# A change to a kernel

A Trainium2 kernel in raw Bass for eight cores. Each change is traced through the code before it is run; then its result is given, and at the end why.

## The inputs

From the reference program:

~~~python
kernel_name = 'mk_macaron_d1_jaxref_1024_c2f859'
def setup_inputs(seed: int = 0):
    np.random.seed(seed)
    _w = jnp.asarray
    def _L0_attn_setup():
        import jax, jax.numpy as jnp
        import numpy as np
        D_MODEL = 1024
        key = jax.random.key(seed)
        kx, kq, kk, kv = jax.random.split(key, 4)
        B, T, D = (4, 2048, D_MODEL)
        bound = np.sqrt(6.0 / D) / np.sqrt(3.0)
        x = jax.random.normal(kx, (B, T, D), dtype=jnp.float32)
        w_q = jax.random.uniform(kq, (D, D), jnp.float32, -bound, bound)
        w_k = jax.random.uniform(kk, (D, D), jnp.float32, -bound, bound)
        w_v = jax.random.uniform(kv, (D, D), jnp.float32, -bound, bound)
        return {'x': x, 'w_q': w_q, 'w_k': w_k, 'w_v': w_v}
    _L0_attn_in = _L0_attn_setup()
    def _L0_ffn_setup():
        import jax, jax.numpy as jnp
        import numpy as np
        EPS = 1e-05
        def _quantize(W):
            gamma = jnp.mean(jnp.abs(W))
            return jnp.clip(jnp.round(W / (gamma + EPS)), -1.0, 1.0)
        key = jax.random.key(seed)
        k_x, k_w1, k_b1, k_w2, k_b2 = jax.random.split(key, 5)
        n_embd = 1024
        d_ff = 4 * n_embd
        B, S = (4, 4096)
        bound1 = 1.0 / np.sqrt(n_embd)
        bound2 = 1.0 / np.sqrt(d_ff)
        x = jax.random.normal(k_x, (B, S, n_embd), dtype=jnp.float32)
        W1 = jax.random.uniform(k_w1, (d_ff, n_embd), jnp.float32, -bound1, bound1)
        b1 = jax.random.uniform(k_b1, (d_ff,), jnp.float32, -bound1, bound1)
        W2 = jax.random.uniform(k_w2, (n_embd, d_ff), jnp.float32, -bound2, bound2)
        b2 = jax.random.uniform(k_b2, (n_embd,), jnp.float32, -bound2, bound2)
        return {'x': x, 'W1': W1, 'b1': b1, 'W2': W2, 'b2': b2}
    _L0_ffn_in = _L0_ffn_setup()
    _d = {
        "L0_attn_x": _L0_attn_in["x"],
        "L0_attn_w_q": _L0_attn_in["w_q"],
        "L0_attn_w_k": _L0_attn_in["w_k"],
        "L0_attn_w_v": _L0_attn_in["w_v"],
        "L0_ffn_W1": _L0_ffn_in["W1"],
        "L0_ffn_b1": _L0_ffn_in["b1"],
        "L0_ffn_W2": _L0_ffn_in["W2"],
        "L0_ffn_b2": _L0_ffn_in["b2"],
    }
    _x0 = _d["L0_attn_x"]
    _d["L0_attn_x"] = jax.random.normal(jax.random.fold_in(jax.random.key(seed), 1), (16, 2048, 1024), dtype=_x0.dtype)
    del _x0
    return _d
~~~

## The kernel

This version passes the check below. Parts that the changes do not touch are left out, as marked.

~~~python
import numpy as np
import ml_dtypes
from contextlib import ExitStack
import concourse.bass as bass
import concourse.mybir as mybir
from concourse.bass_utils import run_bass_kernel_spmd
F32 = mybir.dt.float32
BF16 = mybir.dt.bfloat16
F16 = mybir.dt.float16
FP8 = mybir.dt.float8e4
ALU = mybir.AluOpType
ACTF = mybir.ActivationFunctionType
AX = mybir.AxisListType.X
D = 1024
DC = D // 128
T = 2048
NSEQ = 2
F = 4096
FC = F // 128
FS = F // 512
UT = 4
# ... lines 22 to 39 left out
    QUERIES + "S0 A2 V1 B1 S1 V2 A3 V3 B2 S2 V4 V5 B3 S3 V6 T0 V7 T1 R0 O0 T2 O1 T3 O2 X0 O3",
    QUERIES + "S0 A2 V1 B1 V2 S1 V3 A3 V4 B2 S2 V5 V6 B3 S3 T0 V7 T1 R0 O0 T2 O1 T3 O2 X0 O3",
# ... lines 42 to 49 stand in the diff
BANK = {"A11": ("A", (0, 2)), "S1": ("Y", (0, 1)), "A12": ("A", (1, 3)), "S2": ("A", (0, 2)),
        "S3": ("A", (0, 2)), "A22": ("A", (0, 2)), "S4": ("Y", (0, 1))}
# ... lines 52 to 54 left out
SEQ = [("P1", 0), ("P2", 0), ("P2", 1), ("P6", 0), ("P5", 0), ("P7", 0)]
for _q in range(1, FS):
    SEQ += [("P1", _q)] + ([("P2", _q + 1)] if _q + 1 < FS else [])
    SEQ += [("P4", _q - 1), ("P6", _q), ("P3", _q - 1), ("P5", _q), ("P7", _q)]
# ... lines 59 to 65 stand in the diff
LN_AT = {}
for _i in range(4):
    _k = BLOCKS.index(("C11", 2 * _i))
# ... lines 69 to 73 left out
class Ring:
# ... lines 75 to 77 left out
    def take(self):
        b = self.p
        self.p = (b + 1) % len(self.c)
        self.c[b] += 1
        return b, self.c[b]
# ... lines 83 to 85 left out
    def skip(self, m):
        for _ in range(m):
            self.take()
# ... lines 89 to 93 left out
def products(A, Y):
    at = {}
# ... lines 96 to 102 left out
def build_program():
# ... lines 104 to 109 left out
    wv = nc.dram_tensor("wv", [2, 128, DC, 512], F32, kind="ExternalInput").ap()
    b1r = nc.dram_tensor("b1r", [128, FC], F32, kind="ExternalInput").ap()
    b2r = nc.dram_tensor("b2r", [128, D], F32, kind="ExternalInput").ap()
    idm = nc.dram_tensor("id128", [128, 128], BF16, kind="ExternalInput").ap()
# ... lines 114 to 120 stand in the diff
    wv_d = nc.dram_tensor("wv_d", [2, 128, DC, 512], BF16, kind="Internal").ap()
    ctx = ExitStack()
# ... lines 123 to 125 left out
    big_bf = big.bitcast(BF16)
    big_h = big.bitcast(F16)
    big_f8 = big.bitcast(FP8)
# ... lines 129 to 140 left out
    V0, K0, AV0, XB0, X1 = 0, 4 * 4096, 8 * 4096, 10 * 4096, 11 * 2048
# ... lines 142 to 145 left out
    def AV_(h, ci, lo, hi):
        o = AV0 + h * 4096 + ci * 512
        return big_bf[:, o + lo:o + hi]
    rg = SB("rg", [128, 20480], FP8)
    rg_h = rg.bitcast(F16)
    tsum = rg_h[:, 0:3072].rearrange("p (k e) -> p k e", k=3)
# ... lines 152 to 157 stand in the diff
    def W2Q_(s):
        return rg[:, 0:8192] if s == 0 else big_f8[:, (12 + s) * 8192:(13 + s) * 8192]
    def W2_(fc, k):
        o = k * 4096 + fc % 8 * 512
# ... lines 162 to 165 left out
    def W2S_(r, fc):
        o = (13 + r) * 8192 + fc * 512
        return big_f8[:, o:o + 512]
    def WV_(c, h, ci):
        if c == 0:
            o = V0 + (1 + h) * 4096
# ... lines 172 to 177 stand in the diff
    def X_(c, i):
        if c % 2 == 0:
# ... lines 180 to 183 left out
    hb_t = hb[:, :].rearrange("p (f t) -> p f t", f=FC)
    def A_(i, j, pair):
        t = 2 * pair + i
        return hb_t[:, j * 16:(j + 1) * 16, t * 128:(t + 1) * 128]
# ... lines 188 to 193 stand in the diff
    def h_(fc, lo, hi):
        return hb[:, fc * 512 + lo:fc * 512 + hi]
# ... lines 196 to 204 left out
    xa = SB("xa", [128, 4096], F16)
    xa_bf = xa.bitcast(BF16)
    XT = (xa, big_h[:, XB0:XB0 + 4096])
# ... lines 208 to 212 left out
    xm = SB("xm", [128, D], BF16)
    xm_h = xm.bitcast(F16)
    ym = SB("ym", [128, D], BF16)
    ym_h = ym.bitcast(F16)
    b2h = SB("b2h", [128, D], F32)
    junk = b2h.bitcast(BF16)
    id_sb = SB("id_sb", [128, 128], BF16)
# ... lines 220 to 236 left out
        return ctx.enter_context(nc.psum_tensor(name, [128, 512], F32))
    pA = [PS(f"pA{i}") for i in range(4)]
# ... lines 239 to 244 stand in the diff
    freeA = [SEM(f"freeA{i}") for i in range(4)]
    fullY = [SEM(f"fullY{i}") for i in range(2)]
    freeY = [SEM(f"freeY{i}") for i in range(2)]
    fullT = [SEM(f"fullT{i}") for i in range(2)]
    freeT = [SEM(f"freeT{i}") for i in range(2)]
    dC = SEM("dC")
# ... lines 251 to 253 left out
    dF = [SEM(f"dF{i}") for i in range(21)]
    dW1 = [[SEM(f"dW1{i}_{g}") for g in range(4)] for i in range(2)]
# ... lines 256 to 263 stand in the diff
    v_h = SEM("v_h")
    dS1 = [SEM(f"dS1{i}") for i in range(3)]
    dGQ = SEM("dGQ")
    dGK = [SEM(f"dGK{i}") for i in range(2)]
    dT = [SEM(f"dT{i}") for i in range(2)]
    dGV = SEM("dGV")
    dB = SEM("dB")
    dTB = SEM("dTB")
    dW2 = [SEM(f"dW2{i}") for i in range(3)]
    g_t = SEM("g_t")
# ... lines 274 to 279 left out
    s_q = SEM("s_q")
# ... lines 281 to 284 left out
    v_xm = SEM("v_xm")
# ... lines 286 to 294 left out
    def ln_index():
        at, n = {}, 0
        at["LN1", 0] = n
        n += UT
        for kind, c in ORDER:
# ... lines 300 to 315 left out
    LN = ln_index()
    def steps(c):
        text = STEPS[place(c)] if c + 1 < NU else LAST
        return [(w[0], int(w[1])) for w in text.split()]
    def next_norm(c):
# ... lines 321 to 365 stand in the diff
            for j in range(16):
                if j == 6:
# ... lines 368 to 373 left out
            for j in range(16):
                e.wait_ge(s_q, j + 1)
                if j % 4:
                    load_w2(k, SLOT[k])
# ... lines 378 to 391 stand in the diff
                                in_=W2B_(j, k, piece)).then_inc(dB, 16)
# ... lines 393 to 399 stand in the diff
            if n >= len(ENTRIES):
                return
            what, k = ENTRIES[n]
            s = 13 + n % 3
            if what == "P":
                e.dma_start(out=big_f8[:, s * 8192:(s + 1) * 8192], in_=w2s[k]).then_inc(dW2[n % 3], 16)
            else:
# ... lines 407 to 425 stand in the diff
                return
            at = products(A, Y)
            norm = hooks(kind, c)
            for name, q in SEQ:
                n = pass_of(kind, c) * FS + q + 2
                if name in PIECE_END:
                    b, u = at[name, q]
# ... lines 433 to 438 stand in the diff
            which, cc = next_norm(c)
            for kind, n in steps(c):
                if kind == "Q":
                    A.take()
# ... lines 443 to 487 left out
        for kind, c in ORDER:
            if kind == "AT":
                attention(c)
            else:
# ... lines 492 to 508 stand in the diff
            return ps[:, 0:w].rearrange("p (b i) -> p b i", i=32)
        def gamma(mat):
            b, u = open_bank(Y, freeY)
# ... lines 512 to 518 left out
        def product_a():
            e.wait_ge(dGQ, 16)
            state["a"] = []
            for n in range(16):
# ... lines 523 to 528 stand in the diff
                                 start=(dc == 0), stop=(dc == DC - 1))
# ... lines 530 to 536 stand in the diff
                    e.wait_ge(s_q, fc // 2 + 1)
                w = W1S_(fc // 4 % 3, fc // 2 % 2)
                b, u = open_bank(A, freeA)
                for ci in range(DC):
# ... lines 541 to 543 left out
                m.then_inc(fullA[b], 1)
                if fc == FC - 3:
                    gamma(1)
        def product1(name, q, at, kind, c):
            b, u = at[name, q]
            n = pass_of(kind, c) * FS + q
            free, full, ps = (freeY, fullY, pY) if name in ("P5", "P3") else (freeA, fullA, pA)
            x, need = {"P1": (xt_(kind, 0, 0), 0), "P2": (xt_(kind, 0, 1), 0), "P6": (ts_(1), 2),
                       "P5": (ts_(0), 1), "P7": (xt_(kind, 1, 0), 3), "P3": (xt_(kind, 1, 1), 0),
                       "P4": (ts_(2), 4)}[name]
# ... lines 554 to 560 stand in the diff
                for ci in range(4):
                    o = W1_AT[name] * 1024 + ci * 256 + s * 128
                    m = e.matmul(ps[b][:, s * 256:(s + 1) * 256].rearrange("p (b i) -> p b i", i=32),
                                 W1P_(n % 2)[:, o:o + 128], x[:, :, ci, :],
# ... lines 565 to 567 left out
        def ffn1(kind, c):
# ... lines 569 to 571 left out
            at = products(A, Y)
            transposed("LN1" if kind == "FA" else "LN3", c)
            for name, q in SEQ:
                if name == "F":
                    for p in (FS // 2 - 2, FS // 2 - 1):
                        b, u = at["P4", p]
                        e.wait_ge(freeA[b], u)
                    e.wait_ge(v_h, 3 * FS * pass_of(kind, c) + H_HALF)
# ... lines 580 to 582 left out
        def h_ready(fc):
            if fc >= FC - 4:
                e.wait_ge(freeA[fc % 4], state["h"][fc % 4])
        def ffn2(kind, c):
            if kind == "FA" and c == 0:
                state["h"] = [A.used(b) for b in range(4)]
                banks = []
                for i in range(UT):
                    ring, free, full, ps = ((A, freeA, fullA, pA), (A, freeA, fullA, pA),
# ... lines 592 to 595 left out
                order = [(fc, i) for fc in range(FC // 2) for i in range(UT)]
                order += [(fc, i) for i in range(UT) for fc in range(FC // 2, FC)]
                for fc, i in order:
                    if fc % 2 == 0 and i == 0:
                        e.wait_ge(s_q, 16 + fc // 2 + 1)
                    if i == 0:
                        h_ready(fc)
                    for dh in range(2):
                        ps, full = banks[2 * i + dh]
                        m = e.matmul(ps[:], h_(fc, i * 128, (i + 1) * 128),
                                     W2_(fc, dh),
# ... lines 607 to 612 stand in the diff
                    if (q, pair) != (0, 0):
                        product2(kind, c, q, pair)
            state["ff2"] += 1
        def product2(kind, c, q, pair):
            name = PRODUCTS[q]
            m0 = state["ff2"]
            sums = {"S1": (1, 2), "S3": (3, 4), "S2": (5, 6), "S4": (7, 8)}
            ring, free, full, ps = {"A": (A, freeA, fullA, pA), "Y": (Y, freeY, fullY, pY)}[BANK[name][0]]
# ... lines 621 to 626 left out
            if name in sums:
                e.wait_ge(v_s, 8 * m0 + sums[name][pair])
# ... lines 629 to 638 left out
        def attention(c):
# ... lines 640 to 643 left out
            def queries(co):
                if co % 4 == 0 and c == 0:
                    for b, u in state["a"][co // 4 * DC + 4:(co // 4 + 1) * DC]:
                        e.wait_ge(freeA[b], u)
# ... lines 648 to 651 left out
                m.then_inc(fullA[b], 1)
                exp_at["Q", co] = (b, u)
            def scores(i):
                for ch in range(p + 1):
# ... lines 656 to 658 left out
                    for ci in range(DC):
                        if i == 0 and ch == 0:
                            qb, qu = exp_at["Q", ci]
                            e.wait_ge(freeA[qb], qu)
# ... lines 663 to 667 left out
                    m.then_inc(fullA[b], 1)
# ... lines 669 to 681 left out
            def p_transposes(i):
                nj = p * 4 + i + 1
                for j0 in range(0, nj, 8):
                    b, u = open_bank(R, freeT)
                    for j in range(j0, min(j0 + 8, nj)):
                        if j % 4 == 0:
                            eb, eu = exp_at[i, j // 4]
                            e.wait_ge(freeA[eb], eu)
                        m = e.transpose(pTb[b][:, (j - j0) * 128:(j - j0 + 1) * 128],
                                        P_(i, j * 128, (j + 1) * 128), id_sb[:])
                    m.then_inc(fullT[b], 1)
                    pt_at[i, j0 // 8] = (b, u)
            def outputs(i):
                nj = p * 4 + i + 1
                ring, free, full, ps = ((A, freeA, fullA, pA), (Y, freeY, fullY, pY))[i % 2]
# ... lines 697 to 701 left out
                for j in range(nj):
                    if j % 8 == 0:
                        tb, tu = pt_at[i, j // 8]
                        e.wait_ge(freeT[tb], tu)
                    for dh, b in ((0, b0), (1, b1)):
                        m = e.matmul(ps[b][:], PT_(i, j * 128, (j + 1) * 128),
# ... lines 708 to 714 stand in the diff
                elif kind == "S":
                    scores(n)
                elif kind == "V":
                    values(n)
                elif kind == "T":
                    p_transposes(n)
# ... lines 721 to 726 stand in the diff
                attention(c)
# ... lines 728 to 732 left out
    def vector_prog(e):
        A, Y, R = Ring(4), Ring(2), Ring(2)
        state = {"ff2": 0, "y_of": {}, "thr": 0, "cm": 0, "rows": 0, "b2": 0}
        def stats_first(which, c, i):
# ... lines 737 to 743 left out
            if n >= 4:
                e.wait_ge(v_xm, n - 3)
# ... lines 746 to 753 left out
        def stats(which, c, i):
            stats_first(which, c, i)
            stats_second(which, c, i)
        def norm(which, c, i):
            scaled(which, c, i)
# ... lines 759 to 783 stand in the diff
            e.tensor_tensor(ts_(1), xt_(kind, 1, 1), ts_(0), ALU.subtract).then_inc(v_t, 1)
            e.tensor_tensor(xt_(kind, 1, 0), xt_(kind, 1, 1), xt_(kind, 1, 0), ALU.subtract).then_inc(v_t, 1)
            e.wait_ge(v_t, n + 2)
            e.tensor_tensor(ts_(2), xt_(kind, 0, 1), ts_(1), ALU.subtract).then_inc(v_t, 1)
        def key_tiles(c):
            wait_turned(e, "LN2", c)
            keys = big_bf[:, K0:K0 + DC * T].rearrange("p (c t) -> p c t", c=DC)
            for i in range(UT):
                o = place(c) * 512 + i * 128
# ... lines 793 to 798 stand in the diff
            e.reduce_sum(gs[:, mat:mat + 1], pY[b][:, 0:16], axis=AX).then_inc(freeY[b], 1)
            e.wait_ge(freeY[b], u)
            e.tensor_scalar(gm[:, mat:mat + 1], gs[:, mat:mat + 1], 1.0 / (D * F), EPS_Q,
                            ALU.mult, ALU.add).then_inc(v_thr, 1)
# ... lines 803 to 805 left out
        def rounded(mat, j):
            e.tensor_scalar(w_slot(mat, j), w_slot(mat, j), inv[:, mat:mat + 1], MAGIC,
                            ALU.mult, ALU.add).then_inc(v_rnd, 1)
        def sum_abs(k):
            sem, count = w_sem(1, k)
            e.wait_ge(sem, count)
            e.reduce_sum(gp[:, 1, k:k + 1], w_slot(1, k), axis=AX, apply_absolute_value=True
                         ).then_inc(v_abs, 1)
        def ffn1(kind, c):
# ... lines 815 to 820 left out
            if kind == "FA" and c == 0:
                for j in range(3):
                    rounded(0, j)
                for fc in range(FC):
# ... lines 825 to 832 left out
                    e.wait_ge(fullA[b], u)
                    e.tensor_scalar(h_(fc, 0, 512), pA[b][:], b1_sb[:, fc:fc + 1], 0.0, ALU.add, ALU.max
                                    ).then_inc(freeA[b], 1)
# ... lines 836 to 841 left out
            at = products(A, Y)
            done = 3 * FS * pass_of(kind, c)
            def block(name, q, extra, f_half, t_half, ready):
                nonlocal done
                b, u = at[name, q]
                free, full, ps = (freeY, fullY, pY) if name in ("P5", "P3") else (freeA, fullA, pA)
                e.wait_ge(full[b], u)
                xb, xu = at[ready, q]
                e.wait_ge(freeA[xb], xu)
# ... lines 851 to 868 left out
        def ffn2(kind, c):
            if kind == "FA" and c == 0:
                for j in range(2, 16):
                    rounded(1, j)
                for i in range(UT):
                    ring, free, full, ps = ((A, freeA, fullA, pA), (A, freeA, fullA, pA),
# ... lines 875 to 877 left out
                    for dh in range(2):
                        b, u = ring.take()
                        e.wait_ge(full[b], u)
                        xt = X_(c, i)[:, dh * 512:(dh + 1) * 512]
# ... lines 882 to 889 stand in the diff
            last = {}
            def add(name, pair):
                i, k = BLOCK[name]
                ring, free, full, ps = {"A": (A, freeA, fullA, pA), "Y": (Y, freeY, fullY, pY)}[BANK[name][0]]
# ... lines 894 to 898 left out
                e.wait_ge(full[b], u)
# ... lines 900 to 907 stand in the diff
                e.tensor_tensor(s3[:, pair], A_(1, 0, pair), A_(1, 1, pair), ALU.add).then_inc(v_s, 1)
            for pair in range(2):
                e.wait_ge(v_s, m0 + pair + 1)
                e.tensor_tensor(A_(1, 0, pair), A_(0, 0, pair), A_(1, 0, pair), ALU.subtract).then_inc(v_s, 1)
            for pair in range(2):
                e.wait_ge(g_b2, b2_index(kind, c, 2 * pair + 1))
                add("A11", pair)
                e.wait_ge(v_s, m0 + 4)
                e.tensor_tensor(A_(0, 0, pair), s3[:, pair], A_(0, 0, pair), ALU.subtract).then_inc(v_s, 1)
# ... lines 917 to 922 left out
            for pair in range(2):
                add("A12", pair)
                e.wait_ge(v_s, m0 + 5 + pair)
                e.tensor_tensor(A_(0, 1, pair), A_(0, 1, pair), A_(0, 0, pair), ALU.subtract).then_inc(v_s, 1)
# ... lines 927 to 937 left out
        def attention(c):
# ... lines 939 to 941 left out
            def queries(co):
                b, u = A.take()
                e.wait_ge(fullA[b], u)
                e.tensor_copy(Q_(co, 0, 512), pA[b][:]).then_inc(freeA[b], 1)
            def maxima(i):
# ... lines 947 to 950 left out
                for ch in range(p + 1):
                    b, u = A.take()
                    banks[i, ch] = (b, u)
                    e.wait_ge(fullA[b], u)
# ... lines 955 to 959 left out
            def probabilities(i):
# ... lines 961 to 964 left out
                for j0 in range(0, nj, 8):
                    b, u = R.take()
                    w = min(8, nj - j0) * 128
                    e.wait_ge(fullT[b], u)
                    e.tensor_copy(PT_(i, j0 * 128, j0 * 128 + w), pTb[b][:, 0:w]).then_inc(freeT[b], 1)
            def outputs(i):
                r = c * UT + i
                b, u = banks[i, p]
                e.wait_ge(freeA[b], u)
# ... lines 974 to 979 left out
                ring, free, full, ps = ((A, freeA, fullA, pA), (Y, freeY, fullY, pY))[i % 2]
# ... lines 981 to 991 left out
            for kind, n in steps(c):
# ... lines 993 to 1002 left out
                elif kind == "A":
                    stats(which, cc, n)
                elif kind == "B":
# ... lines 1006 to 1018 stand in the diff
                attention(c)
# ... lines 1020 to 1028 stand in the diff
            if k == "AT" and cc + 1 < NU:
                seq.append(("FA", cc + 1))
            if k == "FA" and cc > 0:
                seq.append(("FB", cc - 1))
        seq.append(("FB", NU - 1))
        return seq.index((kind, c)) * UT + i + 1
    def scalar_prog(e):
        A, Y = Ring(4), Ring(2)
        state = {"abs": 0, "rows": 0}
# ... lines 1038 to 1047 left out
        def sum_abs(mat, j):
            sem, count = w_sem(mat, j)
            e.wait_ge(sem, count)
            if state["abs"] > 0:
                e.wait_ge(s_abs, state["abs"])
            e.activation(junk[:, :], w_slot(mat, j), ACTF.Abs, accum_out=gp[:, mat, j:j + 1]).then_inc(s_abs, 1)
            state["abs"] += 1
        def quantize(mat, j):
            e.wait_ge(v_rnd, 16 * mat + j + 1)
            if mat == 0:
                src = w_slot(mat, j)
                fs = j // 2
# ... lines 1060 to 1067 stand in the diff
                if j >= 4:
                    e.wait_ge(s_q, 16 + j - 3)
            e.activation(dst, src, ACTF.Sign, bias=mag_ap, saturate=False).then_inc(s_q, 1)
        def ffn1(kind, c):
# ... lines 1072 to 1085 left out
            at = products(A, Y)
            def kept(name, q, dst, f_half, func):
                b, u = at[name, q]
                e.wait_ge(fullA[b], u)
                for s in range(2):
                    fc = 4 * q + 2 * f_half + s
# ... lines 1092 to 1098 stand in the diff
                        b, u = at["P2", q - 1]
                        e.wait_ge(freeA[b], u)
# ... lines 1101 to 1115 left out
        def ffn2(kind, c):
            if kind == "FA" and c == 0:
                for j in range(16):
                    quantize(1, j)
# ... lines 1120 to 1127 stand in the diff
            A.more(A_USES)
            Y.more(Y_USES)
        def attention(c):
            p = place(c)
            which, cc = next_norm(c)
            def exponentials(i):
# ... lines 1134 to 1136 left out
                for ch in range(p + 1):
                    b, u = A.take()
                    w = 512 if ch < p else (i + 1) * 128
                    e.activation(P_(i, ch * 512, ch * 512 + w), pA[b][:, 0:w], ACTF.Exp,
                                 bias=negb[:, i:i + 1], accum_out=rs[:, i, ch:ch + 1]
                                 ).then_inc(freeA[b], 1)
# ... lines 1143 to 1146 left out
            for kind, n in steps(c):
# ... lines 1148 to 1153 left out
                elif kind == "O":
                    (A, Y)[n % 2].skip(2)
# ... lines 1156 to 1171 stand in the diff
                            in_=wv_d[h].rearrange("p c d -> p (c d)")).then_inc(dAV[h], 16)
        for dst, src in ((id_sb, idm), (mask_sb, mask), (ones_sb, onesf), (b1_sb, b1r)):
            e.dma_start(out=dst[:], in_=src).then_inc(dC, 16)
# ... lines 1175 to 1180 left out
        for kind, c in ORDER:
# ... lines 1182 to 1188 left out
    def gpsimd_prog(e):
        def add_b2(which, c):
            for i in range(UT):
                e.wait_ge(v_xm, LN[which, c] + i + 1)
# ... lines 1193 to 1240 stand in the diff
                add_b2("LN1", c + 1)
            elif kind == "AT":
                add_b2("LN3", c)
# ... lines 1244 to 1290 left out
~~~

## The check

Each version is built for the chip and then run in the instruction-level simulator with its race detector on. The run must end, and the outputs must be finite and agree with the reference within bounds. A version can fail by a data race, a semaphore race, a deadlock, NaN or inf, wrong values, a read of memory that it has not written, or a refusal by the build. The simulator fills memory that was never written with NaN and refuses most reads of bytes that still belong to an earlier tile. The race detector takes semaphore waits and drains, with what follows from them, as order. Queue order serves between TensorE's matmuls and transposes, except in the row-tile case below; on another engine it does not order a compute instruction's write after an earlier compute instruction's read, whatever the distance. It also counts as data races, when nothing orders them, two engines on one PSUM bank and 32-partition quadrant, reads included; two matmuls from different row tiles of one tiling mode into one bank and quadrant; and two Pool instructions in which different Q7 cores both read or both write the same 16 partitions, the cores being counted from each operand's start partition. A wait on an engine's compute instruction covers its earlier compute instructions. Most reads of SBUF or PSUM bytes last written under another tensor's name are refused, padding included.

## Change 1, to the kernel above

~~~diff
--- before.py
+++ after.py
@@ -42,8 +42,9 @@
 )
 LAST = ("Q0 Q1 Q2 Q3 Q4 Q5 Q6 Q7 V0 S0 V1 V2 S1 V3 V4 S2 V5 V6 S3 T0 V7 T1 "
         "O0 A0 T2 B0 O1 A1 T3 B1 O2 A2 B2 O3 A3 B3 R0 X0")
-SLOT = [13, 14, 15, 12] + list(range(12))
-W1_SLOT = {j: j // 4 * 3 + j % 4 - 1 for j in range(16) if j % 4}
+FREED = [11] + list(range(11))
+SLOT = [13, 14, 15, 12] + FREED
+W1_SLOT = {j: FREED[j // 4 * 3 + j % 4 - 1] for j in range(16) if j % 4}
 MAGIC = 1.5 * 2 ** 23
 DVE_SUMS = (3, 7, 11, 15)
 PRODUCTS = ("A11", "S1", "A12", "S2", "S3", "A22", "S4")
@@ -59,7 +60,6 @@
 SEQ += [("F", 0), ("P4", FS - 1), ("P3", FS - 1)]
 PIECES = (("P1",), ("P2",), ("P6", "P5", "P7"), ("P3", "P4"))
 PIECE_END = {"P1": 0, "P2": 1, "P7": 2, "P3": 3}
-PIECE_AT = (0, 1, 2, 5, 7)
 W1_AT = {"P1": 0, "P2": 1, "P6": 2, "P5": 3, "P7": 4, "P3": 5, "P4": 6}
 BLOCKS = [({"P1": "C11", "P7": "C22", "P3": "C12"}[n], q) for n, q in SEQ if n in ("P1", "P7", "P3")]
 H_HALF = 1 + max(k for k, (n, q) in enumerate(BLOCKS) if q < FS // 2)
@@ -114,7 +114,8 @@
     onesf = nc.dram_tensor("onesf", [128, 128], F32, kind="ExternalInput").ap()
     mask = nc.dram_tensor("mask", [128, 128], BF16, kind="ExternalInput").ap()
     out = nc.dram_tensor("out", [NSEQ * T, D], F32, kind="ExternalOutput").ap()
-    w1q = nc.dram_tensor("w1q", [FS, 128, 7 * 1024], FP8, kind="Internal").ap()
+    w1b = nc.dram_tensor("w1b", [FS, 128, 4096], FP8, kind="Internal").ap()
+    w1q = nc.dram_tensor("w1q", [FS, 128, 4096], FP8, kind="Internal").ap()
     lnx = nc.dram_tensor("lnx", [3 * NU, 16, 32, 4, 256], F16, kind="Internal").ap()
     lnk = nc.dram_tensor("lnk", [3 * NU, 16, 32, 4, 256], BF16, kind="Internal").ap()
     w2s = nc.dram_tensor("w2s", [7, 128, 16 * 512], FP8, kind="Internal").ap()
@@ -152,6 +153,8 @@
     def W1S_(s, fh):
         o = 8192 + s * 4096 + fh * 2048
         return rg[:, o:o + 2048]
+    def W1_(s):
+        return rg[:, 8192 + s * 4096:8192 + (s + 1) * 4096]
     def W1P_(parity):
         o = 6144 + (1 - parity) * 7168
         return rg[:, o:o + 7168]
@@ -172,6 +175,7 @@
         else:
             o = (13 + (ENTRY["AT", c] + h) % 3) * 4096
         return big_bf[:, o + ci * 512:o + (ci + 1) * 512]
+    tb2 = big_f8[:, 3 * 8192:4 * 8192].rearrange("p (a d) -> p a d", a=2)
     def W2B_(j, k, piece):
         return W2Q_(2 * j + piece)[:, k * 4096:(k + 1) * 4096]
     x03 = SB("x03", [128, 4 * D], F32)
@@ -188,6 +192,7 @@
     s3 = SB("s3", [128, 2, 16, 128], BF16)
     tb = s3.bitcast(FP8).reshape([128, 2, 4096])
     part = s3.bitcast(F32).reshape([128, 4, 2, 256])
+    id_h = part.bitcast(F16).reshape([128, 4096])[:, 0:128]
     P1_PART, P7_PART = part[:, 0], part[:, 1]
     def P6_PART(q):
         return part[:, 2 + q % 2]
@@ -239,6 +244,8 @@
     pY = [PS(f"pY{i}") for i in range(2)]
     pT = [PS(f"pT{i}") for i in range(2)]
     pTb = [t.bitcast(BF16) for t in pT]
+    pTh = [t.bitcast(F16) for t in pT]
+    pAb = [t.bitcast(BF16) for t in pA]
     def SEM(name):
         return ctx.enter_context(nc.semaphore(name))
     fullA = [SEM(f"fullA{i}") for i in range(4)]
@@ -256,8 +263,8 @@
     dTS = [SEM(f"dTS{i}") for i in range(2)]
     g_w1 = SEM("g_w1")
     dWr = SEM("dWr")
-    dWr0 = SEM("dWr_pool")
-    dT0 = SEM("dT_pool")
+    v_id = SEM("v_id")
+    dRL = [SEM(f"dRL{i}") for i in range(3)]
     v_tr = SEM("v_tr")
     v_t = SEM("v_t")
     v_k = SEM("v_k")
@@ -321,45 +328,34 @@
         return ("LN1", c + 1) if c + 1 < NU else ("LN3", c)
     def pass_of(kind, c):
         return [k for k in ORDER if k[0] != "AT"].index((kind, c)) - 1
-    def wait_written(e, n):
-        if n > UT:
-            e.wait_ge(dWr, 16 * (n - UT))
-        else:
-            e.wait_ge(dWr0, 16 * n)
+    def tile_of(which, c, i):
+        return LN[which, c] - 2 * UT + i
     def wait_turned(e, which, c):
         u = LN[which, c] // 4
-        if u > 0:
-            e.wait_ge(dT[u % 2], 64 * ((u + 1) // 2))
-        else:
-            e.wait_ge(dT0, 64)
-    def ln_write_on(e, which, c, i):
-        n = LN[which, c] + i
-        src, dst = (ym, lnk) if which == "LN2" else (ym_h, lnx)
-        e.wait_ge(v_tr, n + 1)
-        e.dma_start(out=dst[n // 4, (n % 4) * 4:(n % 4 + 1) * 4].rearrange("a j q e -> (a j) (q e)"),
-                    in_=src[:, :]).then_inc(dWr if n >= UT else dWr0, 16)
-    def ln_read_on(e, which, c):
-        n = LN[which, c]
-        if which == "LN2":
-            src = lnk[n // 4]
-            dst = xa_bf
-        else:
-            src = lnx[n // 4]
-            dst = XT[which == "LN3"]
-        wait_written(e, n + UT)
-        for q in range(4):
-            e.dma_start(out=dst[32 * q:32 * q + 32, 0:4096].rearrange("j (a e) -> j a e", a=16),
-                        in_=src[:, :, q, :].rearrange("a j e -> j a e")
-                        ).then_inc(dT[n // 4 % 2] if n >= UT else dT0, 16)
+        e.wait_ge(dT[u % 2], 64 * (u // 2))
     def sync_prog(e):
         A, Y = Ring(4), Ring(2)
         def load_x(c, i):
             e.dma_start(out=X_(c, i), in_=x[(c * UT + i) * 128:(c * UT + i + 1) * 128, :]
                         ).then_inc(dX[x_sem(c, i)], 16)
         def ln_write(which, c, i):
-            ln_write_on(e, which, c, i)
+            n = tile_of(which, c, i)
+            src, dst = (ym, lnk) if which == "LN2" else (ym_h, lnx)
+            e.wait_ge(v_tr, n + 1)
+            e.dma_start(out=dst[n // 4, (n % 4) * 4:(n % 4 + 1) * 4].rearrange("a j q e -> (a j) (q e)"),
+                        in_=src[:, :]).then_inc(dWr, 16)
         def ln_read(which, c):
-            ln_read_on(e, which, c)
+            n = tile_of(which, c, 0)
+            if which == "LN2":
+                src = lnk[n // 4]
+                dst = xa_bf
+            else:
+                src = lnx[n // 4]
+                dst = XT[which == "LN3"]
+            e.wait_ge(dWr, 16 * (n + UT))
+            for q in range(4):
+                e.dma_start(out=dst[32 * q:32 * q + 32, 0:4096].rearrange("j (a e) -> j a e", a=16),
+                            in_=src[:, :, q, :].rearrange("a j e -> j a e")).then_inc(dT[n // 4 % 2], 16)
         def load_w2(k, s):
             e.dma_start(out=slot(s), in_=w2t[k]).then_inc(dF[s], 16)
         def start():
@@ -378,14 +374,13 @@
                     k += 1
                 if j % 2 == 1:
                     fs = j // 2
-                    e.dma_start(out=w1q[fs, :, 0:2048], in_=W1S_(fs % 3, 0)).then_inc(dS1[fs % 3], 16)
-                    e.dma_start(out=w1q[fs, :, 6144:7168], in_=W1S_(fs % 3, 1)[:, 1024:2048]
-                                ).then_inc(dS1[fs % 3], 16)
+                    e.dma_start(out=w1b[fs], in_=W1_(fs % 3)).then_inc(dS1[fs % 3], 16)
             e.wait_ge(s_abs, 32 - len(DVE_SUMS))
             e.dma_start(out=b2h[:], in_=b2r).then_inc(dB2, 16)
-            e.wait_ge(s_q, 32)
+            e.wait_ge(s_q, 16 + 5)
             for i in range(UT):
                 load_x(1, i)
+            e.wait_ge(s_q, 32)
             for j, k, at in ((0, 0, "A11"), (1, 0, "A12"), (1, 1, "S4")):
                 for piece in range(2):
                     e.dma_start(out=w2s[PRODUCTS.index(at), :, piece * 4096:(piece + 1) * 4096],
@@ -393,7 +388,7 @@
             for i in range(2):
                 e.wait_ge(dTS[i], 16 * FS // 2)
             for i in range(3):
-                e.wait_ge(dS1[i], 32 * len([f for f in range(FS) if f % 3 == i]))
+                e.wait_ge(dS1[i], 16 * len([f for f in range(FS) if f % 3 == i]))
             for g in range(4):
                 load_w1(0, g)
         def load_entry(n):
@@ -407,19 +402,28 @@
                 e.dma_start(out=big_bf[:, s * 4096:(s + 1) * 4096], in_=wv_d[k].rearrange("p c d -> p (c d)")
                             ).then_inc(dW2[n % 3], 16)
         def load_w1(n, g):
-            lo, hi = PIECE_AT[g] * 1024, PIECE_AT[g + 1] * 1024
-            e.dma_start(out=W1P_(n % 2)[:, lo:hi], in_=w1q[n % FS, :, lo:hi]).then_inc(dW1[n % 2][g], 16)
+            fs, to, sem = n % FS, W1P_(n % 2), dW1[n % 2][g]
+            if g < 2:
+                e.dma_start(out=to[:, g * 1024:(g + 1) * 1024], in_=w1b[fs, :, g * 1024:(g + 1) * 1024]
+                            ).then_inc(sem, 16)
+            elif g == 2:
+                e.dma_start(out=to[:, 2048:5120], in_=w1q[fs, :, 0:3072]).then_inc(sem, 16)
+            else:
+                e.dma_start(out=to[:, 5120:6144], in_=w1q[fs, :, 3072:4096]).then_inc(sem, 16)
+                e.dma_start(out=to[:, 6144:7168], in_=w1b[fs, :, 3072:4096]).then_inc(sem, 16)
+        def first_entries():
+            e.wait_ge(dTB, 64)
+            for n in range(3):
+                load_entry(n)
         def hooks(kind, c):
             if kind == "FA":
                 return ("LN3", c - 1) if c > 0 else None
             return ("LN2", c + 1) if c + 1 < NU else None
         def first_loads():
             e.wait_ge(dB, 96)
-            e.wait_ge(dTB, 64)
+            e.wait_ge(g_t, 4)
             for g in range(4):
                 load_w1(1, g)
-            for n in range(3):
-                load_entry(n)
         def ffn1(kind, c):
             if kind == "FA" and c == 0:
                 A.skip(FC)
@@ -433,6 +437,8 @@
                     e.wait_ge(fullY[b] if name == "P3" else fullA[b], u)
                     if n < PASSES * FS:
                         load_w1(n, PIECE_END[name])
+                if n == 4 and name == "P7":
+                    first_entries()
                 if norm and name == "P7" and q % 2 == 1:
                     ln_write(*norm, q // 2)
         def attention(c):
@@ -492,17 +498,34 @@
                 ffn1(kind, c)
                 ffn2(kind, c)
                 if kind == "FA" and c == 0:
-                    A.skip(16)
+                    A.skip(20)
         for i in range(8):
             e.wait_ge(dO[i], 16 * (NU // 2))
     def tensor_prog(e):
         A, Y, R = Ring(4), Ring(2), Ring(2)
-        state = {"ff2": 0}
+        state = {"ff2": 0, "keys": [], "rows": []}
         def open_bank(ring, free):
             b, u = ring.take()
             if u > 1:
                 e.wait_ge(free[b], u - 1)
             return b, u
+        def flipped(which, i, ps, idm):
+            n = LN[which, 0] + i
+            src = [(xm, ym), (xm_h, ym_h)][which == "LN1"][n % 2]
+            e.wait_ge(v_xm, n + 1)
+            for ci in range(DC):
+                m = e.transpose(ps[:, ci * 128:(ci + 1) * 128], src[:, ci * 128:(ci + 1) * 128], idm)
+            return m
+        def first_rows():
+            e.wait_ge(v_id, 1)
+            for i in range(UT):
+                b, u = open_bank(R, freeT)
+                state["rows"].append((b, u))
+                flipped("LN1", i, pTh[b], id_h).then_inc(fullT[b], 1)
+        def first_keys(i):
+            b, u = open_bank(A, freeA)
+            state["keys"].append((b, u))
+            flipped("LN2", i, pAb[b], id_sb[:]).then_inc(fullA[b], 1)
         def transposed(which, c):
             wait_turned(e, which, c)
         def wide(ps, w):
@@ -523,6 +546,8 @@
                 kb, hf = n % DC, n // DC
                 if kb == 0:
                     e.wait_ge(dGK[hf], 16)
+                if n == 5:
+                    first_keys(UT - 1)
                 b, u = open_bank(A, freeA)
                 for dc in range(DC):
                     m = e.matmul(pA[b][:], WQT[:, dc, kb * 128:(kb + 1) * 128], WKT[hf][:, dc, :],
@@ -530,7 +555,8 @@
                 m.then_inc(fullA[b], 1)
                 state["a"].append((b, u))
         def ffn1_direct():
-            transposed("LN1", 0)
+            for b, u in state["rows"]:
+                e.wait_ge(freeT[b], u)
             x8 = xa.rearrange("p (b c i) -> p b c i", c=DC, i=32)
             for fc in range(FC):
                 if fc % 2 == 0:
@@ -554,7 +580,7 @@
             if q == 0 and need:
                 e.wait_ge(v_t, 4 * pass_of(kind, c) + need)
             g = [k for k in range(4) if name in PIECES[k]][0]
-            e.wait_ge(dW1[n % 2][g], 16 * (n // 2 + 1))
+            e.wait_ge(dW1[n % 2][g], (32 if g == 3 else 16) * (n // 2 + 1))
             if u > 1:
                 e.wait_ge(free[b], u - 1)
             for s in range(2):
@@ -607,6 +633,8 @@
                                      start=(fc == 0), stop=(fc == FC - 1))
                         if fc == FC - 1:
                             m.then_inc(full, 1)
+                    if fc == FC - 1 and i > 0:
+                        first_keys(i - 1)
                 return
             for q in range(7):
                 for pair in range(2):
@@ -708,7 +736,11 @@
                                      V_(j, dh * 512, (dh + 1) * 512), start=(j == 0), stop=(j == nj - 1))
                         if j == nj - 1:
                             m.then_inc(full[b], 1)
-            e.wait_ge(v_k, UT * (c + 1))
+            if c == 0:
+                for b, u in state["keys"]:
+                    e.wait_ge(freeA[b], u)
+            else:
+                e.wait_ge(v_k, UT * c)
             for kind, n in steps(c):
                 if kind == "Q":
                     queries(n)
@@ -721,6 +753,7 @@
                 elif kind == "O":
                     outputs(n)
         e.wait_ge(dC, 64)
+        first_rows()
         gamma(0)
         for kind, c in ORDER:
             if kind == "AT":
@@ -759,25 +792,28 @@
             turn(which, c, i)
         def scaled(which, c, i):
             n = LN[which, c] + i
-            flat = xm if which == "LN2" else xm_h
+            if n < 2 * UT:
+                flat = [(xm, ym), (xm_h, ym_h)][which == "LN1"][n % 2]
+            else:
+                flat = xm if which == "LN2" else xm_h
             e.wait_ge(s_rs, n + 1)
-            if n > 0:
-                e.wait_ge(v_tr, n)
+            if n > 2 * UT:
+                e.wait_ge(v_tr, n - 2 * UT)
             e.tensor_scalar(flat[:, :], X_(c, i), mv[:, n % 4, 0:1], rstd[:, n % 4:n % 4 + 1],
                             ALU.subtract, ALU.mult).then_inc(v_xm, 1)
         def turn(which, c, i):
             n = LN[which, c] + i
             flat, turned = (xm, ym) if which == "LN2" else (xm_h, ym_h)
             e.wait_ge(v_xm, n + 1)
-            if n > 0:
-                wait_written(e, n)
+            if n > 2 * UT:
+                e.wait_ge(dWr, 16 * (n - 2 * UT))
             e.transpose(turned[:, :].rearrange("p (q b i) -> p q b i", q=4, b=DC),
                         flat[:, :].rearrange("p (b q j) -> p q b j", b=DC, q=4)).then_inc(v_tr, 1)
         def operand_sums(kind, c):
             n = 4 * pass_of(kind, c)
             wait_turned(e, "LN1" if kind == "FA" else "LN3", c)
             if n == 0:
-                e.wait_ge(dTB, 64)
+                e.wait_ge(g_t, 4)
                 e.wait_ge(dB, 96)
             e.tensor_tensor(ts_(0), xt_(kind, 1, 0), xt_(kind, 0, 0), ALU.subtract).then_inc(v_t, 1)
             e.wait_ge(v_t, n + 1)
@@ -793,6 +829,30 @@
                 e.tensor_copy(keys[:, :, o:o + 128].rearrange("p c (b i) -> p b c i", i=32),
                               xa_bf[:, i * 1024:(i + 1) * 1024].rearrange("p (b c i) -> p b c i", c=DC, i=32)
                               ).then_inc(v_k, 1)
+        def first_keys(i):
+            b, u = A.take()
+            keys = big_bf[:, K0:K0 + DC * T].rearrange("p (c t) -> p c t", c=DC)
+            e.wait_ge(fullA[b], u)
+            e.tensor_copy(keys[:, :, i * 128:(i + 1) * 128], pAb[b][:, :].rearrange("p (c t) -> p c t", c=DC)
+                          ).then_inc(freeA[b], 1)
+        def first_rows():
+            e.wait_ge(dC, 64)
+            e.tensor_copy(id_h, id_sb[:]).then_inc(v_id, 1)
+            def rows(i):
+                b, u = R.take()
+                e.wait_ge(fullT[b], u)
+                e.tensor_copy(xa[:, i * 1024:(i + 1) * 1024].rearrange("p (b c i) -> p c b i", c=DC, i=32),
+                              pTh[b][:, :].rearrange("p (c b i) -> p c b i", c=DC, i=32)).then_inc(freeT[b], 1)
+            for i in range(2):
+                stats("LN1", 0, i)
+            for i in range(2):
+                scaled("LN1", 0, i)
+            for i in range(2):
+                rows(i)
+                stats("LN1", 0, i + 2)
+                scaled("LN1", 0, i + 2)
+            for i in range(2, UT):
+                rows(i)
         def scale(mat):
             b, u = Y.take()
             e.wait_ge(fullY[b], u)
@@ -882,8 +942,13 @@
                         e.scalar_tensor_tensor(xt, ps[b][:], 0.5, xt, ALU.mult, ALU.add).then_inc(free[b], 1)
                         marks.append((free, b, u))
                     state["y_of"][c, i] = marks
+                    if i > 0:
+                        first_keys(i - 1)
                     stats("LN2", 0, i)
-                    norm("LN2", 0, i)
+                    scaled("LN2", 0, i)
+                A.skip(5)
+                first_keys(UT - 1)
+                A.skip(11)
                 return
             m0 = 8 * state["ff2"]
             state["ff2"] += 1
@@ -900,8 +965,6 @@
                 xt = X_(c, 2 * pair + i)[:, k * 512:(k + 1) * 512]
                 e.scalar_tensor_tensor(xt, ps[b][:], 0.5, xt, ALU.mult, ALU.add).then_inc(free[b], 1)
                 last[pair, i, k] = (free, b, u)
-            if m0 == 0:
-                e.wait_ge(dTB, 64)
             for b in range(4):
                 e.wait_ge(freeA[b], A.used(b))
             for pair in range(2):
@@ -1006,13 +1069,7 @@
                     norm(which, cc, n)
                 elif kind == "X":
                     operand_sums("FA" if c + 1 < NU else "FB", cc)
-        def layer_norm(which, c):
-            stats(which, c, 0)
-            for i in range(UT):
-                if i + 1 < UT:
-                    stats(which, c, i + 1)
-                norm(which, c, i)
-        layer_norm("LN1", 0)
+        first_rows()
         scale(0)
         for kind, c in ORDER:
             if kind == "AT":
@@ -1020,9 +1077,6 @@
             else:
                 ffn1(kind, c)
                 ffn2(kind, c)
-                if kind == "FA" and c == 0:
-                    A.skip(16)
-                    key_tiles(0)
     def b2_index(kind, c, i):
         seq = [("FA", 0)]
         for k, cc in ORDER:
@@ -1060,8 +1114,7 @@
                 dst = W1S_(fs % 3, j % 2)
                 if fs >= 3:
                     e.wait_ge(fullA[3], fs - 2)
-                    e.wait_ge(dS1[fs % 3], 32 * (fs // 3))
-                    e.wait_ge(g_w1, 4 * (fs - 2))
+                    e.wait_ge(dS1[fs % 3], 16 * (fs // 3))
             else:
                 src = w_slot(mat, j).rearrange("p (f k d) -> p f k d", f=2, k=2)
                 dst = W2Q_(j // 4).rearrange("p (k f d) -> p f k d", k=2, f=8)[:, j % 4 * 2:j % 4 * 2 + 2]
@@ -1092,7 +1145,8 @@
                     m = e.activation(dst[:, s], pA[b][:, s * 256:(s + 1) * 256], func, bias=b1_sb[:, fc:fc + 1])
                 m.then_inc(freeA[b], 1)
             if pass_of(kind, c) == 0:
-                e.wait_ge(dTB, 64)
+                for i in range(2):
+                    e.wait_ge(dTS[i], 16 * FS // 2)
             for name, q in SEQ:
                 if name == "P1":
                     if q > 0:
@@ -1120,8 +1174,6 @@
                 Y.skip(1)
                 for i in range(UT):
                     inv_std("LN2", 0, i)
-                    if i + 1 < UT:
-                        ln_write_on(e, "LN2", 0, i)
                 A.skip(4)
                 Y.skip(2)
                 return
@@ -1156,16 +1208,15 @@
                 elif kind == "A":
                     inv_std(which, cc, n)
         def product_a():
+            A.skip(UT - 1)
             for n in range(16):
                 kb, hf = n % DC, n // DC
+                if n == 5:
+                    A.skip(1)
                 b, u = A.take()
                 e.wait_ge(fullA[b], u)
                 e.activation(AV_(hf, kb, 0, 512), pA[b][:], ACTF.Copy, scale=1.0 / 32.0
                              ).then_inc(freeA[b], 1)
-                if n == 2:
-                    ln_write_on(e, "LN2", 0, UT - 1)
-                if n == 4:
-                    ln_read_on(e, "LN2", 0)
             e.wait_ge(dGV, 32)
             for h in range(2):
                 e.dma_start(out=big_bf[:, V0 + (1 + h) * 4096:V0 + (2 + h) * 4096],
@@ -1193,48 +1244,57 @@
                 e.tensor_tensor(X_(c, i), X_(c, i), b2h[:], ALU.add).then_inc(g_b2, 1)
         e.memset(mag_t[:], -MAGIC)
         e.memset(eps_t[:], EPS_LN).then_inc(g_h, 1)
-        for i in range(UT):
-            ln_write_on(e, "LN1", 0, i)
-        ln_read_on(e, "LN1", 0)
-        for fs in range(FS):
-            e.wait_ge(s_q, 2 * fs + 2)
-            if fs >= 2:
-                e.wait_ge(dTS[fs % 2], 16 * (fs // 2))
-            f0, f1 = W1S_(fs % 3, 0), W1S_(fs % 3, 1)
-            s2, s1, s3_, s4 = [tb[:, fs % 2, k * 1024:(k + 1) * 1024] for k in range(4)]
-            e.tensor_tensor(s3_, f0[:, 0:1024], f1[:, 0:1024], ALU.subtract, saturate=False).then_inc(g_w1, 1)
-            e.tensor_tensor(s1, f1[:, 0:1024], f1[:, 1024:2048], ALU.add, saturate=False).then_inc(g_w1, 1)
-            e.wait_ge(g_w1, 4 * fs + 2)
-            e.tensor_tensor(s2, s1, f0[:, 0:1024], ALU.subtract, saturate=False).then_inc(g_w1, 1)
-            e.wait_ge(g_w1, 4 * fs + 3)
-            e.tensor_tensor(s4, f0[:, 1024:2048], s2, ALU.subtract, saturate=False).then_inc(g_w1, 1)
-            e.wait_ge(g_w1, 4 * fs + 4)
-            e.dma_start(out=w1q[fs, :, 2048:6144], in_=tb[:, fs % 2]).then_inc(dTS[fs % 2], 16)
         e.wait_ge(dB2, 16)
         e.tensor_scalar(b2h[:], b2h[:], 0.5, None, ALU.mult).then_inc(g_h, 1)
         e.wait_ge(g_h, 2)
         add_b2("LN1", 0)
-        e.wait_ge(s_q, 16 + 8)
+        e.wait_ge(s_q, 16 + 9)
         e.dma_start(out=WQT, in_=wqT).then_inc(dGQ, 16)
         for hf in range(2):
             e.dma_start(out=WKT[hf], in_=wkT[hf]).then_inc(dGK[hf], 16)
         for dh in range(2):
             e.dma_start(out=wv_d[dh], in_=wv[dh]).then_inc(dGV, 16)
+        order = [5, 6, 7, 0, 1, 2, 3, 4]
+        def reload(k):
+            fs, s = order[k], order[k - 3] % 3
+            e.wait_ge(dS1[fs % 3], 16 * (fs // 3 + 1))
+            e.dma_start(out=W1_(s), in_=w1b[fs]).then_inc(dRL[s], 16)
+        loads = [0, 0, 0]
+        at = [5 % 3, 6 % 3, 7 % 3]
+        e.wait_ge(fullA[3], FC // 4)
+        for k, fs in enumerate(order):
+            w = at[k % 3]
+            if k >= 3:
+                loads[w] += 1
+                e.wait_ge(dRL[w], 16 * loads[w])
+            if k >= 2:
+                e.wait_ge(dTS[k % 2], 16 * (k // 2))
+            f0, f1 = W1_(w)[:, 0:2048], W1_(w)[:, 2048:4096]
+            s2, s1, s3_, s4 = [tb[:, k % 2, m * 1024:(m + 1) * 1024] for m in range(4)]
+            e.tensor_tensor(s3_, f0[:, 0:1024], f1[:, 0:1024], ALU.subtract, saturate=False).then_inc(g_w1, 1)
+            e.tensor_tensor(s1, f1[:, 0:1024], f1[:, 1024:2048], ALU.add, saturate=False).then_inc(g_w1, 1)
+            e.wait_ge(g_w1, 4 * k + 2)
+            e.tensor_tensor(s2, s1, f0[:, 0:1024], ALU.subtract, saturate=False).then_inc(g_w1, 1)
+            e.wait_ge(g_w1, 4 * k + 3)
+            e.tensor_tensor(s4, f0[:, 1024:2048], s2, ALU.subtract, saturate=False).then_inc(g_w1, 1)
+            e.wait_ge(g_w1, 4 * k + 4)
+            e.dma_start(out=w1q[fs], in_=tb[:, k % 2]).then_inc(dTS[k % 2], 16)
+            if k + 3 < FS:
+                reload(k + 3)
         e.wait_ge(s_q, 32)
+        e.wait_ge(fullA[3], 14)
         n = 0
-        for i in range(2):
-            e.wait_ge(dTS[i], 16 * FS // 2)
         for at, plus, minus in (("S3", (1, 1), (0, 1)), ("S1", (0, 1), (0, 0)), ("S2", (1, 1), None),
                                 ("A22", (1, 0), None)):
             if n > 0:
                 e.wait_ge(dTB, 16 * n)
             for piece in range(2):
-                x1 = W2B_(*minus, piece) if minus else tb[:, piece]
-                e.tensor_tensor(tb[:, piece], W2B_(*plus, piece), x1, ALU.subtract, saturate=False
+                x1 = W2B_(*minus, piece) if minus else tb2[:, piece]
+                e.tensor_tensor(tb2[:, piece], W2B_(*plus, piece), x1, ALU.subtract, saturate=False
                                 ).then_inc(g_t, 1)
             n += 1
             e.wait_ge(g_t, 2 * n)
-            e.dma_start(out=w2s[PRODUCTS.index(at)], in_=tb[:, :, :].rearrange("p a d -> p (a d)")
+            e.dma_start(out=w2s[PRODUCTS.index(at)], in_=tb2.rearrange("p a d -> p (a d)")
                         ).then_inc(dTB, 16)
         for kind, c in ORDER:
             if kind == "AT" and c + 1 < NU:
~~~

### Trace

1. Hunks in order.
- `FREED` rotates the slots, changing `SLOT` and `W1_SLOT`. `PIECE_AT` is dropped.
- DRAM `w1b` is new and `w1q` shrinks to 4096 columns.
- New views: `W1_(s)` in `rg`, `tb2` in `big`, `id_h` in `s3`, `pTh` and `pAb` in PSUM.
- Semaphores: `dWr0` and `dT0` go; `v_id` and `dRL[0..2]` arrive.
- LN tile numbering is shifted by 8 (`tile_of`, `wait_turned`, `ln_write`, `ln_read`).
- Sync: one `w1b` DMA per fs, an earlier `load_x(1, i)`, `dS1` counts halved, a new `load_w1`, and `first_entries`.
- TensorE and VectorE: `first_rows` through R, `first_keys` through A; `v_k` counts shift by one chunk; A skips change.
- ScalarE: `dS1` and `g_w1` waits change, and its LN DMAs go.
- GpSimd: the W1 sums move later, run in `order` and use `reload`; the W2 sums use `tb2`.

2. Slots. `SLOT[4:]` is 11, 0, 1, ..., 10. `W1_SLOT[1]`=11, `[2]`=0, `[3]`=1, `[5]`=2, `[15]`=`FREED[11]`=10. The start loop loads W2 tile k into the slot freed by the j-th W1 tile, and these agree (first: j=1 and k=4, both slot 11). `X1 = 11*2048` F32 begins at slot 11, so the X of odd chunks covers slots 11 and 12, which hold k=4 and k=3. `s_q` 21 means mat-1 tiles 0..4 are quantized, which covers both. Closed.

3. LN numbering. LN1,0 has n=0..3 and LN2,0 has n=4..7. The first turned group has u=2: `ln_read` increments `dT[0]` by 64 and `wait_turned` waits 64*(2//2)=64. For u=3 it is `dT[1]` at 64; for u=4, `dT[0]` at 128. `ln_write` waits `v_tr` n+1 counted from tile 0, and `turn` now runs only for n≥8. Closed.

4. `first_rows`. Are `xm` and `ym` overwritten too early? `scaled` n=2 rewrites `xm_h` after `rows(0)` waited on `fullT` of the transpose that read it. n=3 follows `rows(1)`, and n=4 follows `rows(2)`. The transposes put eight 128-column f16 blocks in one 2 KiB bank, and `id_h` is written before `v_id`. The copy sends token b*32+i of chunk c to `(b c i)`, which is the layout of `x8`. Closed.

5. A ring. The direct ffn1 takes 32 uses, and ScalarE's `A.skip(4)` shows four more for ffn2. Keys 0..2 get banks 0, 1, 2 at use 10. `product_a` n=0 gets bank 3 use 10, n=4 bank 3 use 11, key 3 bank 0 use 12, and n=15 bank 3 use 14. VectorE skips 5, takes 1, skips 11; ScalarE skips 3, then 1 at n=5; sync skips 20. All agree, and GpSimd's `fullA[3]` 14 is the end of `product_a`, so slot 3 is no longer read by TensorE when `tb2` is written. Does `first_keys(i - 1)` deadlock? TensorE issues it after tile i's matmuls, while VectorE normalises tile i-1 without needing anything later. Closed.

6. `load_w1`. Pieces 0 and 1 come from `w1b`. Columns 2048..6143 come from `w1q` 0..4095. Columns 6144..7167 are `w1b` 3072..4095, which is f1[1024:2048], as before. Piece 3 has two DMAs and a count of 32 per load. `first_loads` overwrites `rg` 6144..13311 after `g_t` 4: the last two W2 sums read only `W2Q_(2)`, `W2Q_(3)` and `tb2`, and `dB` 96 covers the copies out. Closed.

7. W1 sums on GpSimd. `order = [5, 6, 7, 0, 1, 2, 3, 4]` and `at` is [2, 0, 1]. The first three trips read the resident fs=5 in slot 2, fs=6 in slot 0 and fs=7 in slot 1. ScalarE wrote them, and `s_q` 25 covers that. TensorE's reads end at `fullA[3]` 8, fc=31.

8. First reload, `reload(3)`, at the end of k=0: fs=0, s=order[0]%3=2. It waits `dS1[0]` ≥ 16, meaning `w1b[0]` is written, and then overwrites `W1_(2)`. Is the DMA that copies fs=5 out of `W1_(2)` finished? That is sync's `e.dma_start(out=w1b[fs], in_=W1_(fs % 3))`, which increments `dS1[2]`; fs=2 and fs=5 bring it to 32. GpSimd does not wait on `dS1[2]` here. ScalarE's reuse wait for fs=5 is only 16*(5//3)=16. The wait for 32 stands in sync's `start`, after the `s_q` 32 section, and no printed GpSimd wait before `reload(3)` follows from it. `g_w1` and `dS1[0]` do not cover the completion of that read. So a DMA read and a DMA write of slot 2 are unordered. The time between them is long, but it is not an order.

9. `reload(4)`: fs=1, s=6%3=0. It waits `dS1[1]` ≥ 16 and overwrites slot 0, which sync's DMA of fs=6 reads (`dS1[0]` 48). `reload(5)`: fs=2 waits `dS1[2]` ≥ 16 and overwrites slot 1, read by the DMA of fs=7 (`dS1[1]` 48). The same lack of order holds.

10. Later reloads. `reload(6)`, after k=3: s=order[3]%3=0%3=0, while trip k=6 reads `at[6 % 3]`=slot 2. At that moment `reload(4)` into slot 0 has not been waited for, since k=3 waits only `dRL[2]` 16. Two DMA writes of slot 0 are therefore unordered, and trip k=4 reads slot 0 beside the second one. The Trainium skill's DMA page states that DMAs on one queue are not ordered by the queue and that only a completion semaphore gives order. The k=4 wait `dRL[0]` ≥ 16 can also be met by a mixture of both increments.

11. Trip k=6: `loads[2]` becomes 2 and the wait is `dRL[2]` ≥ 32. Increments of `dRL[2]` come only from `reload(3)`, because the s values for k=3..7 are 2, 0, 1, 0, 1. The total is 16, so GpSimd stops there for ever, and `dTS` never reaches 64 for sync. A run that gets past the races hangs.

12. Ranking. The earliest fault is the unordered overwrite of `W1_(2)` at `reload(3)`, followed by slots 0 and 1 and the double write of slot 0. The hang at k=6 is certain too, but comes several trips later. The forecast is a data race on the W1 staging slots in `rg`, with the deadlock behind it.

Verdict before the run: it fails with a data race (chance of passing: 3 in 100).

### Result

The version failed with a data race.

~~~text
RaceCondition: Single-core race (core 0)
WRITE(rg) without proper synchronization with prior op WRITE(rg) that updates dRL0 to 16, but this WRITE only waited on dRL0 >= 0. Both are SDMA packets (numbered per (queue, engine) ring, over the whole run, in the order their producers registered them): prior is packets on SWDGE queue 0 (qPoolDynamic) engines 0,1,2,3,4,5,6,7,8,9,10,11,12,13,14,15 (#8 on engine 0); current is packets on SWDGE queue 0 (qPoolDynamic) engines 0,1,2,3,4,5,6,7,8,9,10,11,12,13,14,15 (#12 on engine 0): same ring (engine 0), but no packet from #8 up to (not including) #12 carries DMB or WB, and a bit on the later pac [cut]
Prior Instruction I-1893 :  PL DMACopy out=[dt.float8e4@rg_set+8192:[[20480, 128], [1, 4096]]] in=[dt.float8e4@w1b_set+524288:[[4096, 128], [1, 4096]]] queue=qPoolDynamic mode=Copy oob_is_err=True cce_op=AluOpType.bypass single_packet=False ant_dge_precooked=False  update:S[dRL0]+=16
Current Instruction I-1916 :  PL DMACopy out=[dt.float8e4@rg_set+8192:[[20480, 128], [1, 4096]]] in=[dt.float8e4@w1b_set+1572864:[[4096, 128], [1, 4096]]] queue=qPoolDynamic mode=Copy oob_is_err=True cce_op=AluOpType.bypass single_packet=False ant_dge_precooked=False  update:S[dRL0]+=16
~~~

## Trying a fix

Step 10 found it: `I-1893` is `reload(4)` (offset 524288, fs=1), `I-1916` is `reload(6)` (1572864, fs=3), both into `rg`+8192. The slot must repeat modulo 3, which also cures step 11. Steps 8 and 9 need full `dS1` counts before the reloads.

~~~diff
--- before.py
+++ after.py
@@ -1257,10 +1257,11 @@
         order = [5, 6, 7, 0, 1, 2, 3, 4]
         def reload(k):
-            fs, s = order[k], order[k - 3] % 3
-            e.wait_ge(dS1[fs % 3], 16 * (fs // 3 + 1))
+            fs, s = order[k], order[k % 3] % 3
             e.dma_start(out=W1_(s), in_=w1b[fs]).then_inc(dRL[s], 16)
         loads = [0, 0, 0]
         at = [5 % 3, 6 % 3, 7 % 3]
         e.wait_ge(fullA[3], FC // 4)
+        for i in range(3):
+            e.wait_ge(dS1[i], 16 * len([f for f in range(FS) if f % 3 == i]))
         for k, fs in enumerate(order):
             w = at[k % 3]
~~~

Reloads 3 to 7 now go to slots 2, 0, 1, 2, 0, each just read by the trip before it. `dRL` ends at 32, 16 and 32, as the trips expect. The `dS1` waits of 48, 48 and 32 cover every copy into `w1b`, and sync issues those before anything that needs these sums, so no cycle appears. The remaining risk is a fault elsewhere in this wide change, such as `tb2` or `first_entries`, where lines are left out. Chance of passing: 72 in 100.

The patched version passed the check.

The run confirms that reload slots 2, 0, 1, 2, 0 remove the race and the hang; the patched version was not run on a chip. That edit cures the fault. "Steps 8 and 9 need full `dS1` counts before the reloads" is false: the `dB2` wait already ordered those reads. The three new waits are extra order. The wait that the patch takes out of `reload` was not needed either: ScalarE's `dS1` waits, which `s_q` 25 follows, already cover the writes of `w1b[0]` to `w1b[4]`, the only blocks that are reloaded.

## Why change 1 failed

Within one ring a later packet's write is not ordered after an earlier write; by the Trainium skill's DMA page, the completion semaphore gives that order. `order[k - 3] % 3` names the right slot only while `order[k - 3]` is still a resident block.

Before the change nothing was reloaded on Pool. ScalarE wrote the slots, and its reuse waited for `e.wait_ge(g_w1, 4 * (fs - 2))` and for the copy's `dS1` count.

A chip would be harmed (not run): trip 4 may sum fs=3 in place of fs=1, and trip 6 waits for 32 where only 16 can come.

The trace in hindsight. Step 10 decided it and names the reported pair; step 11's hang is right by count, not run, and the patched version lacks it.

Step 8 is false in "So a DMA read and a DMA write of slot 2 are unordered"; its list of waits leaves out one that covers the read. GpSimd first waits `e.wait_ge(dB2, 16)`; sync issues the `b2h` load after all the `w1b` copies, on the same queue, both over 128 partitions and so 16 engines. In each ring the later packet's write comes after the earlier packets' reads. Step 9's "The same lack of order holds" falls likewise. Step 12 therefore ranks wrongly: "The earliest fault is the unordered overwrite of `W1_(2)`"; it is the second write of slot 0. The patched version's passing does not show that its added `dS1` waits were needed.

To carry over. When a rotating buffer's refill slot is computed from a permuted block order, tabulate the slot written and the slot read for every trip, including trips whose predecessor was itself reloaded. Before calling an earlier DMA read unordered, look for a wait on a later DMA of the same queue and engines.
